# A change to a kernel

A Trainium2 kernel in raw Bass. Each change is traced through the code before it is run; then its result is given, and at the end why.

## The inputs

The reference program's inputs, by name, type and shape:

~~~text
x: float32 [8, 64, 256, 4]
x_txt: int32 [8, 77]
L0_tok_Wq_w: float32 [64, 64]
L0_tok_Wq_b: float32 [64]
L0_tok_Wk_w: float32 [64, 64]
L0_tok_Wk_b: float32 [64]
L0_tok_Wv_w: float32 [64, 64]
L0_tok_Wv_b: float32 [64]
L0_tok_w_bias: float32 [256, 256]
L0_tok_out_w: float32 [256, 256]
L0_tok_out_b: float32 [256]
L0_tok_ln_g: float32 [256]
L0_tok_ln_b: float32 [256]
L0_tok_local_mask: bool [256, 256]
L0_txt_emb_table: float32 [50257, 64]
L0_txt_conv_w: float32 [3, 64, 64]
L0_txt_conv_b: float32 [64]
L0_txt_spos0: float32 [64, 64]
L0_txt_spos1: float32 [64, 64]
L0_attn_q_proj_weight: float32 [256, 256]
L0_attn_k_proj_weight: float32 [256, 256]
L0_attn_v_proj_weight: float32 [256, 256]
L0_attn_o_proj_weight: float32 [256, 256]
L0_ffn_w_gate: int32 [768, 256]
L0_ffn_w_up: int32 [768, 256]
L0_ffn_w_down: int32 [256, 768]
~~~

## The kernel

This version passes the check below. Parts that the changes do not touch are left out, as marked.

~~~python
from contextlib import ExitStack
import numpy as np
import concourse.bass as bass
from concourse import mybir
B, F, L, H4, D = 8, 64, 256, 4, 64
MODEL = H4 * F
T = 77
S = L + T
HEADS, HD = 16, 16
HIDDEN = 768
P = 128
TILES = [(0, P), (P, P), (2 * P, T)]
KEND = [P, 2 * P, S]
QW = [S, S - P, T]
QOFF = [0, S, 2 * S - P]
PW = sum(QW)
CH = MODEL // P
HC = HIDDEN // P
SB = -(-S // 32)
EPS = 1e-5
PARTS_Q = [0, 1, 2, 0, 1, 0]
PARTS_K = [0, 0, 0, 1, 1, 2]
STK = HD * len(PARTS_Q)
# ... lines 24 to 40 stand in the diff
    i32, u8 = mybir.dt.int32, mybir.dt.uint8
    ALU, ACT, AX = mybir.AluOpType, mybir.ActivationFunctionType, mybir.AxisListType
    ctx = ExitStack()
    with ctx:
        def sb(name, shape, dt=f32):
            return ctx.enter_context(nc.sbuf_tensor(name, shape, dt))
        def sem(name):
            return ctx.enter_context(nc.semaphore(name))
        resid = sb("resid", [P, B, 3, MODEL])
        ident = sb("ident", [P, P])
        identb = sb("identb", [P, P], bf16)
# ... lines 52 to 94 left out
        hpre = early(2, MODEL)
        hn = early(2, MODEL)
        hg = early(2, MODEL)
# ... lines 98 to 101 left out
        mask_sb = sb("mask_sb", [P, 2, L], u8)
        wqkv_sb = sb("wqkv_sb", [P, 3, CH, MODEL])
        wo_sb = sb("wo_sb", [P, 2, MODEL])
# ... lines 105 to 111 stand in the diff
        rest = sb("rest", [P, 4, S])
        qstack = [sb(f"qstack{p}", [P, HEADS * S], bf16) for p in range(2)]
        kstack = [sb(f"kstack{p}", [P, HEADS * S], bf16) for p in range(2)]
# ... lines 115 to 122 stand in the diff
        scale = sb("scale", [P, SB * 32])
        oh = sb("oh", [P, 4, S])
        OT = sb("OT", [P, 2, S])
        row_mask = sb("row_mask", [P, 2])
# ... lines 127 to 133 stand in the diff
        tg = late(S)
        ag = late(S)
        hh = late(2, S)
        hTh = late(HC, S, dt=f16)
        hTl = late(HC, S, dt=f16)
        ost = late(3, MODEL)
        wgu_sb = sb("wgu_sb", [P, 2, CH, HIDDEN], f16)
        wd_sb = sb("wd_sb", [P, HC, MODEL], f16)
        stage = probs[:, :, :, :].rearrange("p a b c -> p (a b c)")
        stage_gu = stage[:, 0:2 * CH * HIDDEN].bitcast(i32).rearrange("p (a c n) -> p a c n", a=2, c=CH)
        stage_d = stage[:, 2 * CH * HIDDEN:2 * CH * HIDDEN + HC * MODEL].bitcast(i32) \
            .rearrange("p (c n) -> p c n", c=HC)
# ... lines 146 to 154 stand in the diff
        mixout_mm mix_avg mix_norm mix_rstd att_rstd ffn_rstd hg_ready resid_ready packed
# ... lines 156 to 163 stand in the diff
            return not isinstance(n, int) or n >= k
        def before(n, k):
            return not isinstance(n, int) or n < k
        @block.sync
        def _(sp):
            def load(dst, src, name):
                sp.dma_start(dst, src).then_inc(s[name], 16)
            def load_x(n):
                load(xs[:, :, :], x_mix[bass.ds(n, 1)].rearrange("a p h l -> (a p) h l"), "x_loaded")
# ... lines 173 to 195 left out
            with sp.Fori(1, B) as n:
                sp.wait_ge(s["q_mm"], n)
                load_x(n)
                sp.wait_ge(s["xfb_ready"], n)
                load_xf(n)
            def store_parts(n, par):
                sp.wait_ge(s["part3"], 4 * n + 4)
                sp.wait_ge(s["part2"], 4 * n + 4)
                for qk in range(2):
                    for part in range(3):
                        sp.dma_start(qk_dram[par][qk, part].rearrange("(c p) t -> p c t", p=P),
                                     parts[:, part, 2 * qk:2 * qk + 2, :]).then_inc(s["parts_stored"], 16)
            def load_stacks(n, par, reused=True):
                sp.wait_ge(s["parts_stored"], 96 * (n + 1))
                sp.sem_inc(s["held_sync"], 1)
                if reused:
                    sp.wait_ge(s["st_mm"], 16 * (n - 1))
                for qk, (dst, order) in enumerate([(QS[par], PARTS_Q), (KS[par], PARTS_K)]):
                    for r, part in enumerate(order):
# ... lines 215 to 226 stand in the diff
                for dst, src in ((out[bass.ds(n, 1), 0:L, :].rearrange("a (t p) m -> p (a t) m", p=P),
                                  ost[:, 0:2, :]),
# ... lines 229 to 239 stand in the diff
            load_stacks(0, 0, False)
            step(0, 0)
            step(1, 1)
            with sp.Fori(1, PAIRS) as i:
                step(2 * i, 0)
                step(2 * i + 1, 1)
            step(B - 2, 0)
            step(LAST, 1)
# ... lines 248 to 254 stand in the diff
            g.memset(ident[:, :], 0.0).then_inc(s["consts_ready"], 1)
            g.memset(identb[:, :], 0.0).then_inc(s["consts_ready"], 1)
# ... lines 257 to 259 left out
            for m in (ident, identb):
# ... lines 261 to 271 left out
            for p in range(2):
                pool.wait_ge(s["stack_ones"], 2 + p)
                g.memset(KS[p][STK:P, :, :], 1.0).then_inc(s["stack_ones"], 1)
# ... lines 275 to 286 left out
            def inverse_root(n, counted, count, dst, src, done):
                pool.wait_ge(s[counted], count)
                g.tensor_tensor(dst[:, :], src[:, :], nhalf[:, 0:src.shape[1]], ALU.pow).then_inc(s[done], 1)
            def gain(n):
                inverse_root(n, "mix_norm", MIX_NORM * n + 6, rs_m, ve_m, "mix_rstd")
                pool.wait_ge(s["mix_norm"], MIX_NORM * (n + 1))
                g.tensor_tensor(hg[:, :, :], hn[:, :, :], gain_row, ALU.mult).then_inc(s["hg_ready"], 1)
# ... lines 294 to 301 stand in the diff
                    .then_inc(s["part3"], 1)
            def keep_past(n, k):
                for kt, (_, rows) in enumerate(TILES):
                    pool.wait_ge(s["exp_done"], 24 * n + 3 * k + kt + 1)
                    pool.sem_inc(s["held_pool"], 1)
# ... lines 307 to 316 left out
            def low_half(n, c):
                pool.wait_ge(s["h_hi"], HC * n + c + 1)
# ... lines 319 to 325 stand in the diff
                gain(n - 1)
            att_inverse_root(0)
            residual_in(LAST)
            third_part(0, 0)
            third_part(0, 1)
            gain(B - 2)
# ... lines 332 to 340 stand in the diff
                    pool.wait_ge(s["parts_stored"], 96 * (n + 1))
                    for c in range(4):
                        third_part(n + 1, c)
                for item in POOL_ORDER:
# ... lines 345 to 350 stand in the diff
                        low_half(n - 1, k)
# ... lines 352 to 358 left out
            for c in range(HC):
                low_half(LAST, c)
        @block.scalar
        def _(act):
# ... lines 363 to 370 left out
            def mixer_exps(n):
# ... lines 372 to 382 left out
                a.activation(tq[:, :, :], PB[0].rearrange("p (c l) -> p c l", c=CH), ACT.Tanh, scale=0.5,
                             bias=bqh[:, 0:1]).then_inc(s["tq_ready"], 1)
# ... lines 385 to 390 left out
            def xt_copy(n):
                act.wait_ge(s["xt_tr"], n + 1)
# ... lines 393 to 396 left out
            def first_parts(n, c):
                act.wait_ge(s["qk_mm"], 4 * n + c + 1)
                if since(n, 1) and c == 0:
                    act.wait_ge(s["parts_stored"], 96 * n)
                a.copy(parts[:, 0, c, :], PB[c % 2][:, 0:S]).then_inc(s["part1"], 1)
            def second_parts(n, c):
                act.wait_ge(s["rest_ready"], 4 * n + c + 1)
                a.copy(parts[:, 1, c, :], rest[:, c, :]).then_inc(s["part2"], 1)
            def v_copy(n, par, t):
                r = TILES[t][1]
                act.wait_ge(s["v_mm"], 3 * n + t + 1)
                if since(n, 2) and t == 0:
                    act.wait_ge(s["pv_mm"], 4 * (n - 1))
                for b in range(2):
                    a.copy(V[par].rearrange("p t (c b j) w -> p t c b j w", b=2, j=4)
# ... lines 412 to 426 stand in the diff
                for kt, (_, rows) in enumerate(TILES):
                    act.wait_ge(s["st_mm"], 16 * n + 2 * k + (1 if kt == 0 else 2))
                    off = 0 if kt < 2 else QW[1]
                    src = half[min(kt, 1)][0:rows, :].rearrange("p (h w) -> p h w", h=2)[:, :, off:off + QW[kt]]
                    a.activation(probs[0:rows, k % 4, :, QOFF[kt]:QOFF[kt] + QW[kt]], src, ACT.Exp,
                                 scale=HD ** -0.5).then_inc(s["exp_done"], 1)
# ... lines 433 to 446 stand in the diff
                    act.wait_ge(s["down_mm"], 3 * n)
# ... lines 448 to 460 stand in the diff
                    kind, k = item[0], int(item[1])
                    if kind == "e":
# ... lines 463 to 470 stand in the diff
            act.wait_ge(s["ffw_cast"], 2)
            step(0, 0)
            step(1, 1)
            with act.Fori(1, PAIRS) as i:
                step(2 * i, 0)
# ... lines 476 to 485 stand in the diff
            v.memset(resid[:, :, 2, :], 0.0).then_inc(s["text_dve"], 1)
# ... lines 487 to 489 left out
            v.tensor_tensor(wbm[:, :, :], wb_sb[:, :, :], mask_sb[:, :, :], ALU.mult).then_inc(s["mix_consts"], 1)
            xe = resid[0:T, :, 2, 0:F]
            x1 = resid[0:T, :, 2, 2 * F:3 * F]
            def text_embed():
# ... lines 494 to 496 left out
                v.scalar_tensor_tensor(out=xe, in0=emb_sb[:, :, :], scalar=float(F) ** 0.5,
                                       in1=pos_sb[:, :].unsqueeze(1).to_broadcast([T, B, F]),
                                       op0=ALU.mult, op1=ALU.add).then_inc(s["text_dve"], 1)
# ... lines 500 to 505 left out
            def text_softmax_in():
                dve.wait_ge(s["text_mm"], 1)
                v.tensor_copy(x1, PB[1][0:T, :].rearrange("p (n f) -> p n f", n=B)).then_inc(s["text_dve"], 1)
# ... lines 509 to 512 left out
                for k, src in enumerate((xe, x1)):
                    v.tensor_tensor(selx[:, k, :, :], src, smx[:, k, :].unsqueeze(2).to_broadcast([T, B, F]),
                                    ALU.subtract).then_inc(s["text_dve"], 1)
# ... lines 516 to 570 left out
            def mix_norm(n):
# ... lines 572 to 579 left out
                dve.sem_inc(s["held_dve"], 1)
# ... lines 581 to 587 left out
                for t in range(2):
                    v.tensor_scalar(hn[:, t, :], hpre[:, t, :], mv_m[:, t, 0:1], rs_m[:, t:t + 1],
                                    ALU.subtract, ALU.mult).then_inc(s["mix_norm"], 1)
            dve.wait_ge(s["loaded_mixw"], 96)
            v.tensor_scalar(bvh[:, :], bv_sb[:, :], 0.5, None, ALU.mult).then_inc(s["mix_consts"], 1)
            v.memset(mx[:, :, :], 0.0).then_inc(s["mix_consts"], 1)
            v.memset(MB[:, S:32 * SB], 1.0).then_inc(s["mix_consts"], 1)
# ... lines 595 to 612 left out
            text_softmax_out()
# ... lines 614 to 620 stand in the diff
                        .then_inc(s[name], 1)
                dve.wait_ge(s[name], base + 3)
                dve.sem_inc(s["held_dve"], 1)
# ... lines 624 to 643 stand in the diff
                    dve.wait_ge(s["part3"], 4 * n + c - 3)
                v.tensor_tensor(rest[:, c, :], PB[c % 2][:, 0:S], parts[:, 0, c, :], ALU.subtract) \
                    .then_inc(s["rest_ready"], 1)
            def row_max(n, u):
                t, h0, nh, per = SM[u]
                rows = TILES[t][1]
# ... lines 650 to 662 stand in the diff
                dve.wait_ge(s["oproj_mm"], 3 * n + (2 if t < 2 else 3))
                src = (MB[:, 0:MODEL], MB[:, MODEL:2 * MODEL], OB[:, 0:MODEL])[t]
                r = resid[0:rows, bass.ds(n, 1), t, :].rearrange("p a m -> p (a m)")
                v.tensor_tensor(r, r, src[0:rows, :], ALU.add).then_inc(s["attn_added"], 1)
            def normalise(n, g):
                ob = (OB, MB)[g % 2]
# ... lines 669 to 674 left out
                v.transpose(scale[:, :], denr[:, :].unsqueeze(2).to_broadcast([P, SB, 32])) \
                    .then_inc(s["norm_steps"], 1)
                dve.wait_ge(s["norm_steps"], 12 * n + 3 * g + 3)
                if since(n, 1):
# ... lines 679 to 754 stand in the diff
            mix_average(LAST)
            mix_norm(B - 2)
# ... lines 757 to 762 stand in the diff
            with dve.Fori(2, B - 2) as n:
                step(n)
            step(B - 2)
            step(LAST)
# ... lines 767 to 780 stand in the diff
            def text_transpose():
                pe.wait_ge(s["consts_ready"], 7)
                pe.wait_ge(s["text_dve"], 4)
                for n in range(B):
                    last = tr((PB[1], MB)[n // 4][0:F, T * (n % 4):T * (n % 4) + T], resid[0:T, n, 2, 0:F], ident[0:T, 0:T])
                last.then_inc(s["text_tr"], 1)
            def text_convolve():
                pe.wait_ge(s["loaded_text"], 64)
                pe.wait_ge(s["text_dve"], 6)
                for n in range(B):
                    for tap in range(3):
                        last = mm(PB[1][0:T, n * F:(n + 1) * F], xcT[:, n, tap:tap + T], conv_sb[:, tap, :],
                                  start=(tap == 0), stop=(tap == 2))
                last.then_inc(s["text_mm"], 1)
            def text_transpose_selectors():
                pe.wait_ge(s["text_dve"], 14)
                for k, b in enumerate((PB[1], MB)):
                    for m in range(B // 2):
                        last = tr(b[:, T * m:T * m + T], selx[:, k, 2 * m:2 * m + 2, :].rearrange("p n f -> p (n f)"),
                                  ident[0:T, 0:T])
                    last.then_inc(s["text_tr"], 1)
            def text_soft_positions():
                pe.wait_ge(s["text_dve"], 16)
                for odd, bank_ in enumerate((PB[1], MB)):
                    r0 = F * odd
                    for k in range(2):
                        for m in range(B // 2):
                            o = F * (B // 2 * k + m)
                            last = mm(bank_[0:T, o:o + F], selT[r0:r0 + F, k, m, :], spos_sb[r0:r0 + F, k, :],
                                      start=True, stop=True)
                    last.then_inc(s["text_mm"], 1)
# ... lines 812 to 826 left out
            def averages(n):
# ... lines 828 to 835 left out
                last.then_inc(s["nd_mm"], 1)
            def mix_project(n):
# ... lines 838 to 840 left out
                for t in range(2):
                    for c in range(CH):
                        last = mm(OB[:, MODEL * t:MODEL * t + MODEL], yT[:, c, P * t:P * t + P], outw_sb[:, c, :],
                                  start=(c == 0), stop=(c == CH - 1))
                last.then_inc(s["mixout_mm"], 1)
# ... lines 846 to 863 left out
            def transpose_tokens(src, name):
                for t, (t0, rows) in enumerate(TILES):
                    for c in range(CH):
# ... lines 867 to 873 stand in the diff
                    pe.wait_ge(s["v_copied"], 6 * n)
                transpose_tokens(xln, "xt_tr")
            def query_key(n, c):
                if c < 2:
                    pe.wait_ge(s["xt_copied"], n + 1)
                else:
                    pe.wait_ge(s["rest_ready"], 4 * n + c - 1)
                for kc in range(CH):
                    last = mm(PB[c % 2][:, 0:S], wqkv_sb[:, c // 2, kc, P * (c % 2):P * (c % 2) + P], xlnT[:, kc, :],
                              start=(kc == 0), stop=(kc == CH - 1))
                last.then_inc(s["qk_mm"], 1)
            def values(n, t):
                if t < 2:
                    pe.wait_ge(s["rest_ready"], 4 * n + 3 + t)
                else:
                    pe.wait_ge(s["v_copied"], 6 * n + 2)
                t0, rows = TILES[t]
                for kc in range(CH):
                    last = mm(PB[t % 2][0:rows, 0:MODEL], xlnT[:, kc, t0:t0 + rows], wqkv_sb[:, 2, kc, :],
                              start=(kc == 0), stop=(kc == CH - 1))
                last.then_inc(s["v_mm"], 1)
            def scores_for_max(n, par, u):
                t, h0, nh, per = SM[u]
                t0, rows = TILES[t]
                if u >= 2:
                    pe.wait_ge(s["row_max"], len(SM) * n + u - 1)
                elif since(n, 1):
                    pe.wait_ge(s["exp_done"], 24 * n - (2 if u == 0 else 0))
                for i in range(nh):
                    h = h0 + i
                    o = 512 * (i // per) + KEND[t] * (i % per)
                    mm(half[u % 2][0:rows, o:o + KEND[t]], QS[par][0:STK, h, t0:t0 + rows], KS[par][0:STK, h, 0:KEND[t]],
                       start=True, stop=False)
# ... lines 907 to 921 stand in the diff
                    if kt < 2:
                        if k == 0:
                            pe.wait_ge(s["row_max"], len(SM) * n + 13 + kt)
# ... lines 925 to 927 left out
                    for i in range(2):
                        o = 512 * i + off
                        last = mm(half[min(kt, 1)][0:rows, o:o + QW[kt]], KS[par][0:STK + 2, 2 * k + i, t0:t0 + rows],
                                  QS[par][0:STK + 2, 2 * k + i, t0:S], start=True, stop=True)
                    if kt != 1:
                        last.then_inc(s["st_mm"], 1)
            def weighted_values(n, par, g):
                pe.wait_ge(s["selected"], 24 * n + 6 * (g + 1))
# ... lines 936 to 942 stand in the diff
                        last = mm((OB, MB)[g % 2][32 * j:32 * j + 32, t0:S], V[par][0:rows, kt, h, :],
                                  probs[0:rows, (h // 2) % 4, h % 2, QOFF[kt]:QOFF[kt] + QW[kt]],
                                  start=(kt == 0), stop=(kt == 2))
                last.then_inc(s["pv_mm"], 1)
            def out_project(n, t):
                t0, rows = TILES[t]
                pe.wait_ge(s["normed"], 4 * n + 4)
                pe.wait_ge(s["packed"], 2 * n + 2)
                dst = (MB[:, 0:MODEL], MB[:, MODEL:2 * MODEL], OB[:, 0:MODEL])[t]
                for c in range(2):
# ... lines 953 to 988 stand in the diff
                for u in range(len(SM)):
                    scores_for_max(n, par, u)
                    if since(n, 1):
                        if u == 1:
                            out_project(n - 1, 0)
                            out_project(n - 1, 1)
# ... lines 995 to 1023 stand in the diff
            pe.wait_ge(s["text_dve"], 18)
            pe.wait_ge(s["tq_ready"], B)
            att_transpose(0)
            query_key(0, 0)
            query_key(0, 1)
            mix_project(B - 2)
            query_key(0, 2)
            query_key(0, 3)
# ... lines 1032 to 1043 left out
            for t in range(3):
                out_project(LAST, t)
# ... lines 1046 to 1055 stand in the diff
    from concourse.bass_utils import run_bass_kernel_spmd
    x = {k: np.asarray(v) for k, v in inputs.items()}
# ... lines 1058 to 1103 left out
~~~

## The check

Each version is built for the chip and then run in the instruction-level simulator with its race detector on. The run must end, and the outputs must be finite and agree with the reference within bounds. A version can fail by a data race, a semaphore race, a deadlock, NaN or inf, wrong values, a read of memory that it has not written, or a refusal by the build. The simulator fills memory that was never written with NaN and refuses most reads of bytes that still belong to an earlier tile. The race detector takes semaphore waits and drains, with what follows from them, as order. Queue order serves between TensorE's matmuls and transposes, except in the row-tile case below; on another engine it does not order a compute instruction's write after an earlier compute instruction's read, whatever the distance. It also counts as data races, when nothing orders them, two engines on one PSUM bank and 32-partition quadrant, reads included; two matmuls from different row tiles of one tiling mode into one bank and quadrant; and two Pool instructions in which different Q7 cores both read or both write the same 16 partitions, the cores being counted from each operand's start partition. A wait on an engine's compute instruction covers its earlier compute instructions. Most reads of SBUF or PSUM bytes last written under another tensor's name are refused, padding included.

## Change 1, to the kernel above

~~~diff
--- before.py
+++ after.py
@@ -24,17 +24,21 @@
 MASKED = -1e30
 LAST = B - 1
 PAIRS = B // 2 - 1
-REST_AFTER = [6, 7, 9, 11]
-PE_ORDER = "s0 s1 g0 s2 w0 g1 s3 g2 s4 w1 s5 g3 s6 w2 g4 s7 g5 w3".split()
-ACT_ORDER = "e0 e1 t0 e2 h0 t1 e3 h1 t2 e4 h2 e5 t3 e6 h3 t4 e7 h4 t5 h5".split()
-DVE_ORDER = "h0 n0 h1 h2 n1 h3 n2 h4 h5 n3".split()
-POOL_ORDER = "s0 s1 s2 h0 s3 h1 s4 h2 s5 s6 h3 p0 s7 h4 h5 p1".split()
+REST_AFTER = [5, 6, 8, 9]
+QK_AFTER = [3, 4, 6, 8]
+DOWN_AFTER = [8, 9, 10]
+PE_ORDER = "s0 s1 g0 u0 s2 w0 g1 u1 s3 g2 s4 u2 w1 g3 s5 u3 s6 g4 w2 u4 s7 g5 u5 w3".split()
+ACT_ORDER = "e0 e1 t0 e2 h0 t1 e3 h1 t2 e4 h2 t3 e5 h3 e6 t4 h4 e7 t5 h5".split()
+DVE_ORDER = "a0 h0 n0 h1 h2 n1 h3 h4 n2 h5 n3".split()
+POOL_ORDER = "s0 s1 a0 s2 h0 s3 h1 s4 h2 s5 h3 s6 p0 h4 s7 h5 p1".split()
 HSCALE = 2.0 ** -4
 ARENA = 13700
 MIX_AVG, MIX_NORM = 4, 8
-LN_STEPS = 10
-SM = [(0, 8 * u, 8, 4) for u in range(2)] + [(1, 4 * u, 4, 2) for u in range(4)] + \
-     [(2, 2 * u, 2, 1) for u in range(8)]
+LN_STEPS = 8
+HH = HEADS // 2
+SM = [unit for h in (0, HH)
+      for unit in [(0, h, HH, 4), (1, h, 4, 2), (1, h + 4, 4, 2)] + [(2, h + 2 * i, 2, 1) for i in range(4)]]
+SMH = len(SM) // 2
 def build(nc, x_mix, x_flat, tokens, pos, wkv, wq, bq, ebk_in, bv_in, wbt, maskt, outw, rows3,
           emb, convw, spos, wqkv_t, wo_t, rmask, wgu, wd, out):
     f32, bf16, f16 = mybir.dt.float32, mybir.dt.bfloat16, mybir.dt.float16
@@ -105,7 +109,9 @@
         st_a = sb("st_a", [P, 3, 6])
         mv_a = sb("mv_a", [P, 3, 2])
         ve_a = sb("ve_a", [P, 3])
+        nm_a = sb("nm_a", [P, 3])
         rs_a = sb("rs_a", [P, 3])
+        nb_a = sb("nb_a", [P, 3])
         xln = sb("xln", [P, 3, MODEL])
         xlnT = sb("xlnT", [P, CH, S])
         parts = sb("parts", [P, 3, 4, S], bf16)
@@ -115,8 +121,8 @@
         QS, KS = ([x[:, :].rearrange("p (h t) -> p h t", h=HEADS) for x in xs2] for xs2 in (qstack, kstack))
         V = [sb(f"V{p}", [P, 3, HEADS, 32])[:, :, :, :] for p in range(2)]
         mx = sb("mx", [P, 3, HEADS])
-        mhl = sb("mhl", [P, 3, 2, HEADS], bf16)
-        mT = sb("mT", [2 * HEADS, S], bf16)
+        mhl = sb("mhl", [P, 3, 2, 2, HH], bf16)
+        mT = [sb(f"mT{p}", [2 * HH, S], bf16) for p in range(2)]
         probs = sb("probs", [P, 4, 2, PW])
         denT = sb("denT", [P, SB * 32])
         denr = sb("denr", [P, SB])
@@ -127,7 +133,9 @@
         st_f = sb("st_f", [P, 3, 6])
         mv_f = sb("mv_f", [P, 3, 2])
         ve_f = sb("ve_f", [P, 3])
+        nm_f = sb("nm_f", [P, 3])
         rs_f = sb("rs_f", [P, 3])
+        nb_f = sb("nb_f", [P, 3])
         xlnf = late(3, MODEL)
         xfh = late(CH, S, dt=f16)
         xfl = late(CH, S, dt=f16)
@@ -146,9 +154,11 @@
         bank = [ctx.enter_context(nc.psum_tensor(f"bank{i}", [P, 1024], f32)) for i in range(4)]
         half = [bank[0], bank[1]]
         PB = [bank[2][:, 0:512], bank[2][:, 512:1024]]
+        TAIL = [(PB[0], PB[1]), (bank[0][:, 0:512], bank[0][:, 512:1024])]
         OB, MB = bank[3][:, 0:512], bank[3][:, 512:1024]
+        TAIL_DOWN = [x[:, 0:MODEL] for x in (MB, OB, bank[1])]
         qk_dram = [nc.dram_tensor(f"qk_parts{p}", [2, 3, MODEL, S], bf16).ap() for p in range(2)]
-        m_dram = [nc.dram_tensor(f"max_rows{p}", [2 * HEADS, S], bf16).ap() for p in range(2)]
+        m_dram = [nc.dram_tensor(f"max_rows{p}", [2 * HH, S], bf16).ap() for p in range(2)]
         names = """loaded_tok loaded_text loaded_mixw loaded_wb loaded_rows loaded_attw loaded_ffw consts_ready gathered
         text_dve text_tr text_act text_mm ffw_cast mix_consts ew_ready
         x_loaded xf_loaded xfb_ready kv_mm q_mm ek_ready tq_ready ekv_ready sg_ready nd_mm
@@ -156,8 +166,8 @@
         att_ln xt_tr xt_copied qk_mm part1 rest_ready part2 part3 v_mm v_copied stack_ones
         parts_stored stacked0 stacked1 row_max_mm row_max maxima_ready mt_tr mt_copied m_stored m_loaded
         st_mm exp_done selected pv_mm norm_steps normed oproj_mm attn_added
-        ffn_ln fxt_tr fx_hi fx_lo gu_mm tanh_done a_ready h_ready h_hi h_lo down_mm final_ready
-        out_stored held_pool held_dve held_sync""".split()
+        ffn_ln att_applied ffn_applied fxt_tr fx_hi fx_lo gate_mm up_mm tanh_done a_ready h_ready h_hi h_lo down_mm final_ready
+        out_stored held_pool held_dve held_sync held_act""".split()
         s = {n: sem(n) for n in names}
         block = ctx.enter_context(nc.Block())
         def since(n, k):
@@ -215,12 +225,12 @@
                         sp.dma_start(dst[HD * r:HD * r + HD, :, :],
                                      qk_dram[par][qk, part].rearrange("(h i) t -> i h t", i=HD)) \
                             .then_inc(s[f"stacked{par}"], 16)
-            def max_rows(n, par):
-                sp.wait_ge(s["mt_copied"], n + 1)
-                sp.dma_start(m_dram[par], mT[:, :]).then_inc(s["m_stored"], 16)
-                sp.wait_ge(s["m_stored"], 16 * (n + 1))
-                sp.dma_start(QS[par][STK:STK + 2, :, :], m_dram[par].rearrange("(r h) t -> r h t", r=2)) \
-                    .then_inc(s["m_loaded"], 16)
+            def max_rows(n, par, hf):
+                sp.wait_ge(s["mt_copied"], 2 * n + hf + 1)
+                sp.dma_start(m_dram[hf], mT[hf][:, :]).then_inc(s["m_stored"], 16)
+                sp.wait_ge(s["m_stored"], 16 * (2 * n + hf + 1))
+                sp.dma_start(QS[par][STK:STK + 2, HH * hf:HH * hf + HH, :],
+                             m_dram[hf].rearrange("(r h) t -> r h t", r=2)).then_inc(s["m_loaded"], 16)
             def store_out(n):
                 sp.wait_ge(s["final_ready"], 3 * n + 3)
                 sp.sem_inc(s["held_sync"], 1)
@@ -229,11 +239,12 @@
                                  (out[bass.ds(n, 1), L:S, :].rearrange("a p m -> (a p) m"), ost[0:T, 2, :])):
                     sp.dma_start(dst, src).then_inc(s["out_stored"], 16)
             def step(n, par):
+                max_rows(n, par, 0)
                 if before(n, LAST):
                     store_parts(n + 1, 1 - par)
                 if since(n, 2):
                     store_out(n - 2)
-                max_rows(n, par)
+                max_rows(n, par, 1)
                 if before(n, LAST):
                     load_stacks(n + 1, 1 - par, since(n, 1))
             store_parts(0, 0)
@@ -248,7 +259,7 @@
             store_out(B - 2)
             store_out(B - 1)
             sp.wait_ge(s["out_stored"], 32 * B)
-            sp.wait_ge(s["m_loaded"], 16 * B)
+            sp.wait_ge(s["m_loaded"], 32 * B)
         @block.gpsimd
         def _(pool):
             g = nc.gpsimd
@@ -294,8 +305,12 @@
                 pool.wait_ge(s["hg_ready"], n + 1)
                 g.tensor_tensor(resid[:, bass.ds(n, 1), 0:2, :].rearrange("p a t m -> p (a t) m"), hg[:, :, :],
                                 shift_row, ALU.add).then_inc(s["resid_ready"], 1)
+            def norm_scales(n, ln, nm, ve, rs, nb, rstd):
+                inverse_root(n, ln, LN_STEPS * (n + 1), rs, ve, rstd)
+                pool.wait_ge(s[rstd], 2 * n + 1)
+                g.tensor_tensor(nb[:, :], nm[:, :], rs[:, :], ALU.mult).then_inc(s[rstd], 1)
             def att_inverse_root(n):
-                inverse_root(n, "att_ln", LN_STEPS * n + 7, rs_a, ve_a, "att_rstd")
+                norm_scales(n, "att_ln", nm_a, ve_a, rs_a, nb_a, "att_rstd")
             def third_part(n, c):
                 pool.wait_ge(s["part2"], 4 * n + c + 1)
                 g.tensor_tensor(parts[:, 2, c, :], rest[:, c, :], parts[:, 1, c, :], ALU.subtract) \
@@ -319,7 +334,7 @@
                 g.tensor_tensor(hTl[:, c, :], hh[:, c % 2, :], hTh[:, c, :], ALU.subtract) \
                     .then_inc(s["h_lo"], 1)
             def ffn_inverse_root(n):
-                inverse_root(n, "ffn_ln", LN_STEPS * n + 7, rs_f, ve_f, "ffn_rstd")
+                norm_scales(n, "ffn_ln", nm_f, ve_f, rs_f, nb_f, "ffn_rstd")
             residual_in(0)
             with pool.Fori(1, B - 1) as n:
                 residual_in(n)
@@ -332,9 +347,8 @@
             third_part(0, 2)
             third_part(0, 3)
             gain(LAST)
+            att_inverse_root(1)
             def step(n):
-                if before(n, LAST):
-                    att_inverse_root(n + 1)
                 if since(n, 1):
                     ffn_inverse_root(n - 1)
                 if before(n, LAST):
@@ -345,6 +359,9 @@
                     kind, k = item[0], int(item[1])
                     if kind == "s":
                         keep_past(n, k)
+                    elif kind == "a":
+                        if before(n, LAST - 1):
+                            att_inverse_root(n + 2)
                     elif kind == "p":
                         pack(n, k)
                     elif since(n, 1):
@@ -412,15 +429,28 @@
                            [0:r, t, :, b, :, HD * b:HD * b + HD],
                            PB[t % 2][0:r, 0:MODEL].rearrange("p (c b j w) -> p c b j w", c=2, b=2, j=4)[:, :, b]) \
                         .then_inc(s["v_copied"], 1)
-            def chunks(n):
-                for c in range(4):
-                    first_parts(n, c)
-                    second_parts(n, c)
-            def mt_copy(n):
-                act.wait_ge(s["mt_tr"], n + 1)
-                if since(n, 1):
-                    act.wait_ge(s["m_stored"], 16 * n)
-                a.copy(mT[:, :], OB[0:2 * HEADS, :].bitcast(bf16)[:, 0:S]).then_inc(s["mt_copied"], 1)
+            def chunk(n, c):
+                first_parts(n, c)
+                second_parts(n, c)
+            def mt_copy(n, hf):
+                act.wait_ge(s["mt_tr"], 2 * n + hf + 1)
+                if since(n, 1):
+                    act.wait_ge(s["m_stored"], 16 * (2 * n + hf - 1))
+                a.copy(mT[hf][:, :], OB[0:2 * HH, :].bitcast(bf16)[:, 0:S]).then_inc(s["mt_copied"], 1)
+            def norm_apply(n, rs, nb, rstd, applied, dst):
+                act.wait_ge(s[rstd], 2 * n + 2)
+                act.sem_inc(s["held_act"], 1)
+                for t in range(3):
+                    a.activation(dst[:, t, :], resid[:, bass.ds(n, 1), t, :].rearrange("p a m -> p (a m)"),
+                                 ACT.Identity, bias=nb[:, t:t + 1], scale=rs[:, t:t + 1]).then_inc(s[applied], 1)
+            def att_apply(n):
+                if since(n, 1):
+                    act.wait_ge(s["xt_tr"], n)
+                norm_apply(n, rs_a, nb_a, "att_rstd", "att_applied", xln)
+            def ffn_apply(n):
+                if since(n, 1):
+                    act.wait_ge(s["fxt_tr"], n)
+                norm_apply(n, rs_f, nb_f, "ffn_rstd", "ffn_applied", xlnf)
             def exps(n, k):
                 if since(n, 1) or k >= 4:
                     act.wait_ge(s["pv_mm"], 4 * n + k // 2 - 1)
@@ -433,14 +463,14 @@
             def fx_high(n):
                 act.wait_ge(s["fxt_tr"], n + 1)
                 if since(n, 1):
-                    act.wait_ge(s["gu_mm"], HC * n)
+                    act.wait_ge(s["up_mm"], HC * n)
                 a.copy(xfh[:, :, :], bank[2][:, :].rearrange("p (c w) -> p c w", c=2)[:, :, 0:S]) \
                     .then_inc(s["fx_hi"], 1)
-            def gate_tanh(n, c):
-                act.wait_ge(s["gu_mm"], HC * n + c + 1)
+            def gate_tanh(n, c, src=PB[0]):
+                act.wait_ge(s["gate_mm"], HC * n + c + 1)
                 if since(n, 1) or c >= 1:
                     act.wait_ge(s["a_ready"], HC * n + c)
-                a.activation(tg[:, :], PB[0][:, 0:S], ACT.Tanh, scale=0.5 / 127.0).then_inc(s["tanh_done"], 1)
+                a.activation(tg[:, :], src[:, 0:S], ACT.Tanh, scale=0.5 / 127.0).then_inc(s["tanh_done"], 1)
             def h_high(n, c):
                 act.wait_ge(s["h_ready"], HC * n + c + 1)
                 if since(n, 1) and c == 0:
@@ -448,13 +478,20 @@
                 a.copy(hTh[:, c, :], hh[:, c % 2, :]).then_inc(s["h_hi"], 1)
             def step(n, par):
                 if before(n, LAST):
+                    att_apply(n + 1)
                     xt_copy(n + 1)
-                    chunks(n + 1)
-                    v_copy(n + 1, 1 - par, 0)
-                mt_copy(n)
+                    chunk(n + 1, 0)
+                if since(n, 1):
+                    ffn_apply(n - 1)
                 if before(n, LAST):
-                    v_copy(n + 1, 1 - par, 1)
-                    v_copy(n + 1, 1 - par, 2)
+                    chunk(n + 1, 1)
+                mt_copy(n, 0)
+                if before(n, LAST):
+                    chunk(n + 1, 2)
+                    chunk(n + 1, 3)
+                    for t in range(3):
+                        v_copy(n + 1, 1 - par, t)
+                mt_copy(n, 1)
                 if since(n, 1):
                     fx_high(n - 1)
                 for item in ACT_ORDER:
@@ -463,8 +500,10 @@
                         exps(n, k)
                     elif since(n, 1):
                         (gate_tanh if kind == "t" else h_high)(n - 1, k)
+            att_apply(0)
             xt_copy(0)
-            chunks(0)
+            for c in range(4):
+                chunk(0, c)
             act.wait_ge(s["stack_ones"], 8)
             for t in range(3):
                 v_copy(0, 0, t)
@@ -476,10 +515,11 @@
                 step(2 * i + 1, 1)
             step(B - 2, 0)
             step(LAST, 1)
+            ffn_apply(LAST)
             fx_high(LAST)
-            for item in ACT_ORDER:
-                if item[0] != "e":
-                    (gate_tanh if item[0] == "t" else h_high)(LAST, int(item[1]))
+            for c in range(HC):
+                gate_tanh(LAST, c, TAIL[c % 2][0])
+                h_high(LAST, c)
         @block.vector
         def _(dve):
             v = nc.vector
@@ -614,7 +654,7 @@
             mix_step(2, cast_ffn_weights, text_selectors)
             with dve.Fori(3, B - 1) as n:
                 mix_step(n)
-            def norm_stats(n, name, stats, mv, ve):
+            def norm_stats(n, name, stats, mv, nm, ve):
                 base = LN_STEPS * n
                 for t in range(3):
                     v.bn_stats(stats[:, t, :], resid[:, bass.ds(n, 1), t, :].rearrange("p a m -> p (a m)")) \
@@ -624,20 +664,15 @@
                 for t in range(3):
                     v.bn_aggr(mv[:, t, :], stats[:, t, :]).then_inc(s[name], 1)
                 dve.wait_ge(s[name], base + 6)
+                v.tensor_scalar(nm[:, :], mv[:, :, 0], -1.0, None, ALU.mult).then_inc(s[name], 1)
                 v.tensor_scalar(ve[:, :], mv[:, :, 1], EPS, None, ALU.add).then_inc(s[name], 1)
-            def norm_apply(n, name, mv, rs, rstd, dst):
-                dve.wait_ge(s[rstd], n + 1)
-                for t in range(3):
-                    v.tensor_scalar(dst[:, t, :], resid[:, bass.ds(n, 1), t, :].rearrange("p a m -> p (a m)"),
-                                    mv[:, t, 0:1], rs[:, t:t + 1], ALU.subtract, ALU.mult).then_inc(s[name], 1)
             def att_stats(n):
                 dve.wait_ge(s["resid_ready"], n + 1)
                 dve.sem_inc(s["held_dve"], 1)
-                norm_stats(n, "att_ln", st_a, mv_a, ve_a)
-            def att_apply(n):
-                if since(n, 1):
-                    dve.wait_ge(s["xt_tr"], n)
-                norm_apply(n, "att_ln", mv_a, rs_a, "att_rstd", xln)
+                if since(n, 1):
+                    dve.wait_ge(s["att_applied"], 3 * n)
+                dve.sem_inc(s["held_dve"], 1)
+                norm_stats(n, "att_ln", st_a, mv_a, nm_a, ve_a)
             def take_rest(n, c):
                 dve.wait_ge(s["part1"], 4 * n + c + 1)
                 if since(n, 1):
@@ -650,13 +685,14 @@
                 dve.wait_ge(s["row_max_mm"], len(SM) * n + u + 1)
                 src = half[u % 2][0:rows, :].rearrange("p (h w) -> p h w", h=nh)[:, :, 0:KEND[t]]
                 v.tensor_reduce(mx[0:rows, t, h0:h0 + nh], src, axis=AX.X, op=ALU.max).then_inc(s["row_max"], 1)
-            def split_max(n):
-                dve.wait_ge(s["row_max"], len(SM) * (n + 1))
-                if since(n, 1):
-                    dve.wait_ge(s["mt_tr"], n)
-                v.tensor_scalar(mhl[:, :, 0, :], mx[:, :, :], -1.0, None, ALU.mult).then_inc(s["maxima_ready"], 1)
-                dve.wait_ge(s["maxima_ready"], 2 * n + 1)
-                v.scalar_tensor_tensor(out=mhl[:, :, 1, :], in0=mx[:, :, :], scalar=-1.0, in1=mhl[:, :, 0, :],
+            def split_max(n, hf):
+                dve.wait_ge(s["row_max"], len(SM) * n + SMH * (hf + 1))
+                if since(n, 1):
+                    dve.wait_ge(s["mt_tr"], 2 * n + hf - 1)
+                m = mx[:, :, HH * hf:HH * hf + HH]
+                v.tensor_scalar(mhl[:, :, hf, 0, :], m, -1.0, None, ALU.mult).then_inc(s["maxima_ready"], 1)
+                dve.wait_ge(s["maxima_ready"], 4 * n + 2 * hf + 1)
+                v.scalar_tensor_tensor(out=mhl[:, :, hf, 1, :], in0=m, scalar=-1.0, in1=mhl[:, :, hf, 0, :],
                                        op0=ALU.mult, op1=ALU.subtract).then_inc(s["maxima_ready"], 1)
             def add_attention(n, t):
                 rows = TILES[t][1]
@@ -679,76 +715,73 @@
                     dve.wait_ge(s["packed"], 2 * (n - 1) + g // 2 + 1)
                 v.scalar_tensor_tensor(out=oh[:, g, :], in0=scale[:, 0:S], scalar=row_mask[:, g % 2:g % 2 + 1],
                                        in1=ob[:, 0:S], op0=ALU.mult, op1=ALU.mult).then_inc(s["normed"], 1)
-            def ffn_apply(n):
-                if since(n, 1):
-                    dve.wait_ge(s["fxt_tr"], n)
-                norm_apply(n, "ffn_ln", mv_f, rs_f, "ffn_rstd", xlnf)
             def ffn_stats(n):
                 dve.wait_ge(s["attn_added"], 3 * n + 3)
                 dve.sem_inc(s["held_dve"], 1)
-                norm_stats(n, "ffn_ln", st_f, mv_f, ve_f)
+                if since(n, 1):
+                    dve.wait_ge(s["ffn_applied"], 3 * n)
+                dve.sem_inc(s["held_dve"], 1)
+                norm_stats(n, "ffn_ln", st_f, mv_f, nm_f, ve_f)
             def fx_low(n):
                 dve.wait_ge(s["fx_hi"], n + 1)
                 if since(n, 1):
-                    dve.wait_ge(s["gu_mm"], HC * n)
+                    dve.wait_ge(s["up_mm"], HC * n)
                 v.tensor_tensor(xfl[:, :, :], bank[2][:, :].rearrange("p (c w) -> p c w", c=2)[:, :, 0:S],
                                 xfh[:, :, :], ALU.subtract).then_inc(s["fx_lo"], 1)
-            def hidden(n, c):
+            def hidden(n, c, banks=PB):
                 dve.wait_ge(s["tanh_done"], HC * n + c + 1)
-                v.scalar_tensor_tensor(out=ag[:, :], in0=tg[:, :], scalar=1.0, in1=PB[0][:, 0:S],
+                v.scalar_tensor_tensor(out=ag[:, :], in0=tg[:, :], scalar=1.0, in1=banks[0][:, 0:S],
                                        op0=ALU.add, op1=ALU.mult).then_inc(s["a_ready"], 1)
                 dve.wait_ge(s["a_ready"], HC * n + c + 1)
+                dve.wait_ge(s["up_mm"], HC * n + c + 1)
                 if since(n, 1) or c >= 2:
                     dve.wait_ge(s["h_lo"], HC * n + c - 1)
                 v.scalar_tensor_tensor(out=hh[:, c % 2, :], in0=ag[:, :], scalar=HSCALE / (2 * 127.0 ** 2),
-                                       in1=PB[1][:, 0:S], op0=ALU.mult, op1=ALU.mult).then_inc(s["h_ready"], 1)
-            def finish(n, t):
+                                       in1=banks[1][:, 0:S], op0=ALU.mult, op1=ALU.mult).then_inc(s["h_ready"], 1)
+            def finish(n, t, banks=None):
                 if since(n, 1) and t == 0:
                     dve.wait_ge(s["out_stored"], 32 * n)
                 rows = TILES[t][1]
                 dve.wait_ge(s["down_mm"], 3 * n + (2 if t < 2 else 3))
-                src = (OB[:, 0:MODEL], OB[:, MODEL:2 * MODEL], MB[:, 0:MODEL])[t]
+                src = (banks or (MB[:, 0:MODEL], MB[:, MODEL:2 * MODEL], OB[:, 0:MODEL]))[t]
                 v.scalar_tensor_tensor(out=ost[0:rows, t, :], in0=src[0:rows, :], scalar=1.0 / (127.0 * HSCALE),
                                        in1=resid[0:rows, bass.ds(n, 1), t, :].rearrange("p a m -> p (a m)"),
                                        op0=ALU.mult, op1=ALU.add).then_inc(s["final_ready"], 1)
             def step(n):
                 for u in range(len(SM)):
                     row_max(n, u)
-                    if before(n, LAST):
-                        if u == 0:
-                            att_stats(n + 1)
-                        if u == 1:
-                            att_apply(n + 1)
-                        if u in REST_AFTER:
-                            take_rest(n + 1, REST_AFTER.index(u))
+                    if u == SMH - 1:
+                        split_max(n, 0)
+                    if before(n, LAST) and u in REST_AFTER:
+                        take_rest(n + 1, REST_AFTER.index(u))
                     if since(n, 1):
                         if u == 2:
                             add_attention(n - 1, 0)
                             add_attention(n - 1, 1)
-                        if u == 4:
+                        if u == 3:
                             add_attention(n - 1, 2)
                             ffn_stats(n - 1)
-                        if u == 5:
-                            ffn_apply(n - 1)
                     if since(n, 2):
-                        if u == 10:
+                        if u == 11:
                             finish(n - 2, 0)
                             finish(n - 2, 1)
                         if u == 12:
                             finish(n - 2, 2)
-                split_max(n)
+                split_max(n, 1)
                 if since(n, 1):
                     fx_low(n - 1)
                 for item in DVE_ORDER:
                     kind, k = item[0], int(item[1])
                     if kind == "n":
                         normalise(n, k)
+                    elif kind == "a":
+                        if before(n, LAST - 1):
+                            att_stats(n + 2)
                     elif since(n, 1):
                         hidden(n - 1, k)
             text_positions()
             dve.wait_ge(s["text_dve"], 18)
             att_stats(0)
-            att_apply(0)
             mix_divide(LAST)
             take_rest(0, 0)
             take_rest(0, 1)
@@ -757,6 +790,7 @@
             take_rest(0, 2)
             take_rest(0, 3)
             mix_norm(LAST)
+            att_stats(1)
             dve.wait_ge(s["loaded_attw"], 48)
             step(0)
             step(1)
@@ -767,14 +801,13 @@
             for t in range(3):
                 add_attention(LAST, t)
             ffn_stats(LAST)
-            ffn_apply(LAST)
             for t in range(3):
                 finish(B - 2, t)
             fx_low(LAST)
             for c in range(HC):
-                hidden(LAST, c)
+                hidden(LAST, c, TAIL[c % 2])
             for t in range(3):
-                finish(LAST, t)
+                finish(LAST, t, TAIL_DOWN)
         @block.tensor
         def _(pe):
             mm, tr = nc.tensor.matmul, nc.tensor.transpose
@@ -867,7 +900,7 @@
                         last = tr(PB[c][:, t0:t0 + rows], src[0:rows, t, P * c:P * c + P], ident[0:rows, 0:rows])
                 last.then_inc(s[name], 1)
             def att_transpose(n):
-                pe.wait_ge(s["att_ln"], LN_STEPS * (n + 1))
+                pe.wait_ge(s["att_applied"], 3 * (n + 1))
                 if since(n, 3):
                     pe.wait_ge(s["h_ready"], HC * (n - 2))
                 if since(n, 1):
@@ -907,15 +940,17 @@
                     last = mm(half[u % 2][0:rows, o + t0:o + t0 + rows], identb[:, 0:rows], causal[:, 0:rows],
                               start=False, stop=True)
                 last.then_inc(s["row_max_mm"], 1)
-            def transpose_max(n):
-                pe.wait_ge(s["maxima_ready"], 2 * n + 2)
-                if since(n, 1):
+            def transpose_max(n, hf):
+                pe.wait_ge(s["maxima_ready"], 4 * n + 2 * hf + 2)
+                if hf == 0 and since(n, 1):
                     pe.wait_ge(s["attn_added"], 3 * n)
-                if since(n, 2):
+                if hf == 1 and since(n, 2):
                     pe.wait_ge(s["final_ready"], 3 * (n - 1))
+                elif hf == 1:
+                    pe.wait_ge(s["mt_copied"], 2 * n + 1)
                 for t, (t0, rows) in enumerate(TILES):
-                    last = tr(OB[0:2 * HEADS, :].bitcast(bf16)[:, t0:t0 + rows],
-                              mhl[0:rows, t, :, :].rearrange("p a h -> p (a h)"), identb[0:rows, 0:rows])
+                    last = tr(OB[0:2 * HH, :].bitcast(bf16)[:, t0:t0 + rows],
+                              mhl[0:rows, t, hf, :, :].rearrange("p a h -> p (a h)"), identb[0:rows, 0:rows])
                 last.then_inc(s["mt_tr"], 1)
             def scores_transposed(n, par, k):
                 for kt, (t0, rows) in enumerate(TILES):
@@ -936,7 +971,7 @@
                 if g >= 2:
                     pe.wait_ge(s["normed"], 4 * n + g - 1)
                 elif g == 0:
-                    pe.wait_ge(s["mt_copied"], n + 1)
+                    pe.wait_ge(s["mt_copied"], 2 * n + 2)
                 for kt, (t0, rows) in enumerate(TILES):
                     for j in range(4):
                         h = 4 * g + j
@@ -953,36 +988,44 @@
                     last = mm(dst[0:rows, :], OT[:, c, t0:t0 + rows], wo_sb[:, c, :], start=(c == 0), stop=(c == 1))
                 last.then_inc(s["oproj_mm"], 1)
             def ffn_transpose(n):
-                pe.wait_ge(s["ffn_ln"], LN_STEPS * (n + 1))
+                pe.wait_ge(s["ffn_applied"], 3 * (n + 1))
                 if not before(n, LAST):
                     pe.wait_ge(s["h_ready"], HC * n)
                 else:
                     pe.wait_ge(s["v_copied"], 6 * B if isinstance(n, int) and n == B - 2 else 6 * (n + 3))
                 transpose_tokens(xlnf, "fxt_tr")
-            def gate_up(n, c):
+            def ffn_product(n, c, gu, dst):
+                for kc in range(CH):
+                    for x in (xfh, xfl):
+                        last = mm(dst[:, 0:S], wgu_sb[:, gu, kc, P * c:P * c + P], x[:, kc, :],
+                                  start=(kc == 0 and x is xfh), stop=(kc == CH - 1 and x is xfl))
+                last.then_inc(s[("gate_mm", "up_mm")[gu]], 1)
+            def gate(n, c):
                 if c == 0:
                     pe.wait_ge(s["fx_lo"], n + 1)
                 else:
+                    pe.wait_ge(s["a_ready"], HC * n + c)
+                ffn_product(n, c, 0, PB[0])
+            def up(n, c):
+                if c:
                     pe.wait_ge(s["h_ready"], HC * n + c)
-                for gu in range(2):
-                    for kc in range(CH):
-                        for x in (xfh, xfl):
-                            last = mm(PB[gu][:, 0:S], wgu_sb[:, gu, kc, P * c:P * c + P],
-                                      x[:, kc, :], start=(kc == 0 and x is xfh), stop=(kc == CH - 1 and x is xfl))
-                last.then_inc(s["gu_mm"], 1)
+                ffn_product(n, c, 1, PB[1])
+            def down_products(dst, t, c):
+                t0, rows = TILES[t]
+                for x in (hTh, hTl):
+                    last = mm(dst[0:rows, :], x[:, c, t0:t0 + rows], wd_sb[:, c, :],
+                              start=(c == 0 and x is hTh), stop=(c == HC - 1 and x is hTl))
+                return last
             def down(n, t):
                 if t == 0:
                     pe.wait_ge(s["h_hi"], HC * (n + 1))
                     pe.wait_ge(s["h_lo"], HC * (n + 1))
-                    pe.wait_ge(s["attn_added"], 3 * B if not before(n, LAST) else 3 * (n + 2))
-                    if not before(n, LAST):
-                        pe.wait_ge(s["final_ready"], 3 * n)
-                t0, rows = TILES[t]
-                dst = (OB[:, 0:MODEL], OB[:, MODEL:2 * MODEL], MB[:, 0:MODEL])[t]
+                    pe.wait_ge(s["attn_added"], 3 * (n + 2))
+                if t == 2 and before(n, B - 2):
+                    pe.wait_ge(s["mt_copied"], 2 * (n + 2) + 1)
+                dst = (MB[:, 0:MODEL], MB[:, MODEL:2 * MODEL], OB[:, 0:MODEL])[t]
                 for c in range(HC):
-                    for x in (hTh, hTl):
-                        last = mm(dst[0:rows, :], x[:, c, t0:t0 + rows], wd_sb[:, c, :],
-                                  start=(c == 0 and x is hTh), stop=(c == HC - 1 and x is hTl))
+                    last = down_products(dst, t, c)
                 last.then_inc(s["down_mm"], 1)
             def step(n, par, turns):
                 pe.wait_ge(s[f"stacked{par}"], 192 * turns)
@@ -995,29 +1038,31 @@
                         if u == 3:
                             out_project(n - 1, 2)
                     if before(n, LAST):
-                        if u == 4:
+                        if u == 2:
                             att_transpose(n + 1)
-                        if u in (5, 6, 8, 10):
-                            query_key(n + 1, (5, 6, 8, 10).index(u))
-                    if since(n, 2) and u in (7, 9, 11):
-                        down(n - 2, (u - 7) // 2)
+                        if u in QK_AFTER:
+                            query_key(n + 1, QK_AFTER.index(u))
+                    if u == SMH + 1:
+                        transpose_max(n, 0)
+                    if since(n, 2) and u in DOWN_AFTER:
+                        down(n - 2, DOWN_AFTER.index(u))
+                    if before(n, LAST) and u in (11, 12):
+                        values(n + 1, u - 11)
                 if before(n, LAST):
-                    values(n + 1, 0)
-                transpose_max(n)
-                if before(n, LAST):
-                    values(n + 1, 1)
                     values(n + 1, 2)
+                transpose_max(n, 1)
                 if since(n, 1):
                     ffn_transpose(n - 1)
-                pe.wait_ge(s["m_loaded"], 16 * (n + 1))
                 for item in PE_ORDER:
                     kind, k = item[0], int(item[1])
                     if kind == "s":
+                        if k in (0, 4):
+                            pe.wait_ge(s["m_loaded"], 32 * n + 16 * (k // 4 + 1))
                         scores_transposed(n, par, k)
                     elif kind == "w":
                         weighted_values(n, par, k)
                     elif since(n, 1):
-                        gate_up(n - 1, k)
+                        (gate if kind == "g" else up)(n - 1, k)
             text_soft_positions()
             averages(LAST)
             pe.wait_ge(s["loaded_attw"], 48)
@@ -1046,10 +1091,25 @@
             for t in range(3):
                 down(B - 2, t)
             ffn_transpose(LAST)
-            for c in range(HC):
-                gate_up(LAST, c)
-            for t in range(3):
-                down(LAST, t)
+            for c in range(HC + 1):
+                if c < HC:
+                    if c == 0:
+                        pe.wait_ge(s["fx_lo"], B)
+                    elif c >= 2:
+                        pe.wait_ge(s["a_ready"], HC * LAST + c - 1)
+                    ffn_product(LAST, c, 0, TAIL[c % 2][0])
+                    if c >= 2:
+                        pe.wait_ge(s["h_ready"], HC * LAST + c - 1)
+                    ffn_product(LAST, c, 1, TAIL[c % 2][1])
+                if c == 1:
+                    pe.wait_ge(s["final_ready"], 3 * LAST)
+                if c:
+                    pe.wait_ge(s["h_hi"], HC * LAST + c)
+                    pe.wait_ge(s["h_lo"], HC * LAST + c)
+                    for t in range(3):
+                        last = down_products(TAIL_DOWN[t], t, c - 1)
+                        if c == HC:
+                            last.then_inc(s["down_mm"], 1)
 def kernel(**inputs):
     import concourse.bacc as bacc
     from concourse import mybir as mb
~~~

### Trace

1. Hunks in order.
- Constants: new REST_AFTER, QK_AFTER, DOWN_AFTER and engine orders. LN_STEPS goes from 10 to 8. SM is regrouped into two head halves, with SMH = 7.
- Buffers: nm/nb vectors added; mhl is [P,3,2,2,8]; mT becomes two [16,S] tiles; m_dram becomes [16,S] per half. TAIL and TAIL_DOWN are added over banks 0, 1, PB, OB and MB.
- Semaphores: att_applied, ffn_applied and held_act are new; gate_mm/up_mm replace gu_mm.
- SP: max_rows runs per half, with two m_loaded DMAs per step.
- Pool: norm_scales writes rs, then nb.
- Act: applies both norms; chunks are interleaved with two mt_copy calls.
- DVE: split_max per half, stats one step earlier, hidden/finish with bank arguments.
- PE: transpose_max per half, gate and up separate, down with MB for t = 0, 1 and OB for t = 2, and a pipelined tail.

2. Does SM still agree with the two score halves? Each group has 1 + 2 + 4 = 7 units, 14 in all. `half[u % 2]` is reused after the wait `len(SM) * n + u - 1`, so unit u-2 has been reduced. Units 12 and 13 use half 0 and half 1. `len(SM) * n + 13 + kt` frees them for kt = 0 and 1. The first units wait for exp_done 24n-2 and 24n, as their half needs.

3. Norm counts. norm_stats gives 3 + 3 + 2 = 8 increments, equal to LN_STEPS. Pool waits for 8(n+1), raises rstd to 2n+1, waits for that, then makes nb at 2n+2; Act waits for 2n+2. Could DVE overwrite st, mv, nm or ve too early? att_stats(m) waits for att_applied 3m, and those applies followed both Pool instructions. Pool's next rs write follows att_ln, hence also that wait. The ffn copies have the same form. nm, rs and nb are each written before their first read.

4. Start and end of stats. att_stats(0), then att_stats(1), precede step 0, and `a0` in step n does n+2, through step 5 for n = 7. att_stats(1) needs att_applied 3, which Act's att_apply(0) gives. Pool's `att_inverse_root(1)` comes after gain(LAST), whose mix_norm precedes att_stats(1) on DVE. No cycle.

5. Does the interleaving deadlock in a middle step, say n = 3? PE query_key c = 2 at u = 6 needs take_rest 0, done on DVE after row_max 5. At u = 8, c = 3 needs take_rest 1, after row_max 6. Act reaches chunk 1 after ffn_apply(2), fed by DVE's stats at u = 3. `transpose_max(n, 0)` at u = 8 needs split_max after row_max 6. down t = 2 at u = 10 waits for mt_copied 7, which follows chunk 1. values at u = 11 and 12 need rests 2 and 3, produced after DVE units 8 and 9. All advance.

6. OB and MB. transpose_max(n,0) waits for attn_added 3n. down(n-2,2) waits for mt_copied 2n+1 before overwriting OB. transpose_max(n,1) waits for final_ready 3(n-1), or mt_copied when n < 2. weighted_values waits for mt_copied 2n+2. MB's two down outputs are read only at the second down_mm. Closed.

7. split_max reuse: hf = 0 waits for mt_tr 2n-1, which is transpose (n-1,0); hf = 1 waits for 2n, which is (n-1,1). mT[hf] waits for m_stored 16(2n+hf-1), the previous store of that half. maxima_ready counts 4n+1 to 4n+4 match.

8. Gate and up were split; does `ag` lose its order? gate(c) waits only for a_ready 6n+c, not for h_ready. DVE's write of ag for c must follow its read for c-1, and queue order does not serve there. It does wait for tanh_done, and ACT_ORDER places h(c-1), which waits for h_ready, before each t(c): h0 t1, h1 t2, h2 t3, h3 t4, h4 t5. That wait carries the read, so it closes. The tail alternates gate_tanh and h_high likewise.

9. PB in the new product order: gate(c) follows a_ready for c-1, and up(c) follows h_ready for c-1. up(0) issues after gate(0)'s fx_lo wait. In the tail, bank 0 is free because out_project(LAST) followed all exps. MB and OB follow `final_ready, 3 * LAST`, and three separate banks hold the tail sums.

10. m_loaded. In each step SP issues load (n,0): `sp.dma_start(QS[par][STK:STK + 2, HH * hf:HH * hf + HH, :],` with `.then_inc(s["m_loaded"], 16)`. It then runs store_parts and store_out, and in max_rows(n,1) waits for mt_copied 2n+2 and m_stored 16(2n+2), then issues load (n,1) on the same semaphore. PE waits at k = 0 for `32 * n + 16 * (k // 4 + 1)`, which for n = 0 is 16, and at k = 4 for 32.

11. Is load 0's increment known to have landed before load 1 can increment? mt_copied 2 comes from Act after PE's transpose_max(0,1), which precedes PE's first m_loaded wait. m_stored 32 counts only the stores to m_dram. part2, part3 and final_ready carry nothing from this step's m_loaded. SP itself waits for m_loaded only at the kernel's end, so no wait on m_loaded orders load 1's increments after load 0's.

12. What does the wait for 16 then prove? The Trainium skill's DMA page says that two DMAs in flight sharing one semaphore can fill each other's count, and that completion is not FIFO per issuing engine. Load 1's increments can therefore meet a wait meant for load 0. For n = 3 the same holds at 112, with 128 as the total. The old code had one load per step, and PE's wait preceded the next, so this is new.

13. Across steps the count is sound: PE takes 32n+32 at k = 4 before the next step's transposes, so load (n+1,0) is ordered after it. m_stored also stays sound, since SP waits out each store before issuing the next.

14. Weighing: counts, banks and deadlock checks close. The m_loaded wait at 32n+16 can be met by different increments on every step, whatever the usual timing. The forecast is a semaphore race, first at step 0.

Verdict before the run: it fails with a semaphore race (chance of passing: 12 in 100).

### Result

The version failed with a semaphore race.

~~~text
SemaphoreRace: SP (I-125) increments semaphore 155:m_loaded from 16 to 32 and is not ordered after PE (I-3947)'s wait for it >= 16, which can be met by SP (I-113) (incremented it to 16) and also by this update: on hardware the wait may pass after either.
~~~

## Trying a fix

Trace steps 10 to 12 found this fault. SP (I-113) and SP (I-125) are loads (0,0) and (0,1), raising m_loaded to 16 and 32; PE (I-3947) waits for 16 at k = 0. The fix tried here issues the second load only after SP has waited for the first's count on `m_loaded`.

~~~diff
--- before.py
+++ after.py
@@ -230,4 +230,6 @@
                 sp.dma_start(m_dram[hf], mT[hf][:, :]).then_inc(s["m_stored"], 16)
                 sp.wait_ge(s["m_stored"], 16 * (2 * n + hf + 1))
+                if hf:
+                    sp.wait_ge(s["m_loaded"], 32 * n + 16)
                 sp.dma_start(QS[par][STK:STK + 2, HH * hf:HH * hf + HH, :],
                              m_dram[hf].rearrange("(r h) t -> r h t", r=2)).then_inc(s["m_loaded"], 16)
~~~

SP now holds load (n,1) until m_loaded reaches 32n+16, so its increments follow those that PE's first wait counts. Load (n+1,0) already follows PE's wait for 32n+32. No deadlock arises, because load (n,0) is issued earlier and needs nothing from the second half. No semaphore or buffer is added. The remaining risk is a later fault in the reordered norm, bank or tail code that this early stop hid; the traced counts there close. Chance of passing: 77 in 100.

The patched version passed the check.

The pass confirms that with SP waiting for `32 * n + 16` before the second load, no later fault shows in the simulator; the patched version was not run on a chip. The fault is cured: the first load has landed before the second can add to the count. A semaphore per half, at the load's increment, at PE's wait and at SP's wait at the kernel's end, would be another cure; each would then count 16 per step.

## Why change 1 failed

The rule: an increment that a wait for at least a count did not count, but that could meet it in place of one that it counted, is safe only if it is ordered after that wait or after the increments that the wait counted. The second load had neither order. Before the change one load per step sufficed, since the next step's transposes came after PE's wait.

The failing version was not run on a chip.

The trace in hindsight. The forecast was right. Steps 10 to 12 decided it, and their values hold: 16 and 32 at n = 0, 112 and 128 at n = 3. The patched version's pass settles the doubts of steps 3 to 9 for the simulator only.

To carry over. When one DMA per step becomes two on the same semaphore and a wait counts only the first, check that this wait, or the first's completion, is ordered before the second is issued; where it is not, one cure is to give each in-flight load its own semaphore.
